# A change to a kernel

A Trainium2 kernel in raw Bass. Each change is traced through the code before it is run; then its result is given, and at the end why.

## The inputs

The reference program's inputs, by name, type and shape:

~~~text
L0_attn_x: float32 [8, 512, 128]
L0_attn_ln_w: float32 [128]
L0_attn_ln_b: float32 [128]
L0_attn_in_proj_w: float32 [772, 128]
L0_attn_conv_w: float32 [512, 4]
L0_attn_conv_b: float32 [512]
L0_attn_dt_bias: float32 [4]
L0_attn_A_log: float32 [4]
L0_attn_D: float32 [4]
L0_attn_norm_w: float32 [256]
L0_attn_out_proj_w: float32 [128, 256]
L0_ffn_w_gate: float32 [352, 128]
L0_ffn_w_up: float32 [352, 128]
L0_ffn_w_down: float32 [128, 352]
L1_attn_w_attn: float32 [384, 128]
L1_attn_b_attn: float32 [384]
L1_attn_w_proj: float32 [128, 128]
L1_attn_b_proj: float32 [128]
L1_ffn_wqkv: float32 [2, 128, 1536]
L1_ffn_q_scale: float32 [2, 64]
L1_ffn_k_scale: float32 [2, 64]
L1_ffn_wo: float32 [2, 512, 128]
L1_ffn_ln_g: float32 [2, 128]
L1_ffn_ln_b: float32 [2, 128]
L1_ffn_w1: float32 [2, 128, 682]
L1_ffn_b1: float32 [2, 682]
L1_ffn_w2: float32 [2, 341, 128]
L1_ffn_b2: float32 [2, 128]
~~~

## The kernel

This version passes the check below. Parts that the changes do not touch are left out, as marked.

~~~python
import numpy as np
from contextlib import ExitStack
import concourse.bass as bass
from concourse import mybir
F32 = mybir.dt.float32
BF16 = mybir.dt.bfloat16
U32 = mybir.dt.uint32
ALU = mybir.AluOpType
ACT = mybir.ActivationFunctionType
AX = mybir.AxisListType
P = 128
B, L, D = 8, 512, 128
TL = L // P
NT = B * TL
# ... lines 15 to 21 left out
DEPTH, H2, HD2, WIN = 2, 8, 64, 64
INNER = H2 * HD2
HID = 341
class Signal:
    def __init__(self, sem, per, depth=1):
        self.sem, self.per, self.depth = sem, per, depth
    def done(self, i, k=0, back=0):
        return i * self.per + ((self.depth - back) * self.per + k + 1)
def start(eng, *signals):
    for s in signals:
        eng.sem_inc(s.sem, s.per * s.depth)
def need(eng, s, i, k=0):
    eng.wait_ge(s.sem, s.done(i, k))
def free(eng, s, i, k=0, back=1):
    eng.wait_ge(s.sem, s.done(i, k, back))
def hold(eng, held):
    eng.sem_inc(held, 1)
# ... lines 39 to 42 left out
def mamba_phase(nc, sb, sem, g, w):
    X, MV, R, C, banks = g["X"], g["MV"], g["R"], g["consts"], g["banks"]
# ... lines 45 to 55 left out
    HT = sb("a_ht", [P, L])
# ... lines 57 to 81 left out
    S = lambda name, per: Signal(sem("a_" + name), per)
    held, ln_here = sem("a_held"), S("ln_here", 3)
    u_ready, x_u, h_ready = S("u_ready", TL), S("x_u", TL), S("h_ready", TL)
    ht_ps, ht_ready = S("ht_ps", TL), S("ht_ready", 1)
# ... lines 86 to 98 left out
    with nc.Block() as block:
        @block.vector
        def _(v):
# ... lines 102 to 112 left out
            with v.Fori(0, B) as i:
# ... lines 114 to 117 left out
                for t in range(TL):
                    j = i * TL + t
                    free(v, ht_ps, i, t)
                    v.tensor_scalar(H[:, t, :], tile2(X, j), LN[:, 0, t:t + 1], LN[:, 2, t:t + 1],
                                    ALU.subtract, ALU.mult).then_inc(h_ready.sem, 1)
                    free(v, x_u, i, t)
                    v.tensor_scalar(U[:, t, :], tile2(X, j), LN[:, 0, t:t + 1], LN[:, 1, t:t + 1],
                                    ALU.subtract, ALU.mult).then_inc(u_ready.sem, 1)
# ... lines 126 to 214 left out
        def _(p):
# ... lines 216 to 226 left out
            with p.Fori(0, B) as i:
# ... lines 228 to 251 left out
        def _(a):
            start(a, ht_ready, tap0, conv_th, z_th, sp_exp, e_ready, ex_ready, xt_ready, sq, yt_ready)
# ... lines 254 to 256 left out
            with a.Fori(0, B) as i:
                need(a, ht_ps, i, TL - 1)
                free(a, z_ps, i, TL - 1)
                a.activation(HT[:], banks[:, 4, :], ACT.Identity, bias=ln_b, scale=ln_w).then_inc(ht_ready.sem, 1)
                for b in range(4):
                    need(a, proj, i, b)
                    free(a, xc_ready, i, b)
                    a.activation(YH[:, b, :], banks[:, b, :], ACT.Identity, bias=conv_b[:, b:b + 1],
# ... lines 265 to 274 left out
                for t in range(TL):
# ... lines 276 to 286 left out
                    a.activation(XT[:, t, :], banks[:, 4 if t % 2 == 0 else 7, 0:3 * P],
                                 ACT.Identity).then_inc(xt_ready.sem, 1)
                for t in range(TL):
# ... lines 290 to 295 left out
                    a.activation(YT[:, t, :], banks[:, t % 2, 0:DI], ACT.Identity).then_inc(yt_ready.sem, 1)
        @block.tensor
        def _(pe):
            start(pe, ht_ps, proj, z_ps, seg_ps, misc_ps, xt_ps, y_ps, st_ps, yt_ps, out_ps)
            pe.wait_ge(setup, 5)
            with pe.Fori(0, B) as i:
# ... lines 302 to 305 left out
                need(pe, ht_ready, i)
                for b in range(4):
# ... lines 308 to 311 left out
                    pe.matmul(banks[:, b, :], WIN_[:, NZ + b * P:NZ + (b + 1) * P], HT[:]).then_inc(proj.sem, 1)
                for t in range(TL):
# ... lines 314 to 317 left out
                    pe.matmul(banks[:, 5 + t % 2, 0:NZ], HT[:, t * P:(t + 1) * P],
                              WIN_[:, 0:NZ]).then_inc(z_ps.sem, 1)
                for t in range(TL):
# ... lines 321 to 340 left out
                    elif t == 1:
# ... lines 342 to 384 left out
def fp4_ffn_phase(nc, sb, sem, g, w):
    X, MV, R, C, banks = g["X"], g["MV"], g["R"], g["consts"], g["banks"]
# ... lines 387 to 402 left out
    HT = sb("b_ht", [P, TL, 3 * P])
# ... lines 404 to 406 left out
    S = lambda name, per: Signal(sem("b_" + name), per)
# ... lines 408 to 414 left out
    ht_ps, ht_ready, y_ps, x_out = S("ht_ps", TL), S("ht", TL), S("y_ps", TL), S("x_out", TL)
    with nc.Block() as block:
        @block.vector
        def _(v):
            start(v, ln_here, v_ready, x_max, x_rec, x_e, x_round, g_silu, h_ready, h_max, h_rec, h_e, h_round, x_out)
            with ExitStack() as scratch:
# ... lines 421 to 438 left out
                v.tensor_tensor(wn, wn, wm, ALU.subtract).then_inc(wq, 1)
                v.wait_ge(wq, 9)
                v.tensor_tensor(blocks(raw), blocks(wn), bc(ws[:, 2, :], BLK), ALU.mult).then_inc(wq, 1)
            with v.Fori(0, B) as i:
# ... lines 443 to 446 left out
                for t in range(TL):
                    v.tensor_scalar(V[:, t * P:(t + 1) * P], tile2(X, i * TL + t), LN[:, 0, t:t + 1],
                                    LN[:, 1, t:t + 1], ALU.subtract, ALU.mult).then_inc(v_ready.sem, 1)
# ... lines 450 to 465 left out
                v.scalar_tensor_tensor(XW[:, 4, :], XW[:, 2, :], MAGIC, XW[:, 3, :], ALU.add, ALU.subtract,
# ... lines 467 to 488 left out
                for t in range(TL):
# ... lines 490 to 493 left out
                    v.scalar_tensor_tensor(HW[:, t, 3, :], HW[:, t, 2, :], MAGIC, HW[:, t, 3, :], ALU.add,
                                           ALU.subtract, reverse1=True).then_inc(h_round.sem, 1)
# ... lines 496 to 500 left out
        def _(p):
            start(p, x_scale, x_n, x_q, h_scale, h_n, h_q)
            with p.Fori(0, B) as i:
# ... lines 504 to 531 left out
        def _(a):
            start(a, x_r, xt_ready, g_th, h_r, ht_ready)
            a.preload_act_table(ACT.Exp)
            for half in range(2):
                a.wait_ge(wt_ps, half + 1)
                a.activation(WGU[:, half * FF0:(half + 1) * FF0], banks[:, half, 0:FF0],
                             ACT.Identity).then_inc(wt_ready, 1)
            a.wait_ge(wt_ps, 3)
            for k in range(3):
                a.activation(WD[0:KD[k], k, :], banks[0:KD[k], 2, k * P:(k + 1) * P],
                             ACT.Identity).then_inc(wt_ready, 1)
            with a.Fori(0, B) as i:
# ... lines 544 to 548 left out
                a.activation(XT[:], banks[:, 4, :], ACT.Identity).then_inc(xt_ready.sem, 1)
# ... lines 550 to 558 left out
                for t in range(TL):
                    need(a, ht_ps, i, t)
                    free(a, y_ps, i, t)
                    a.activation(HT[:, t, :], banks[:, 5 + t % 2, 0:3 * P], ACT.Identity).then_inc(ht_ready.sem, 1)
        @block.tensor
        def _(pe):
# ... lines 565 to 577 left out
            with pe.Fori(0, B) as i:
# ... lines 579 to 590 left out
                for t in range(TL):
                    need(pe, h_q, i, t)
                    need(pe, ht_ready, i, t - 2) if t >= 2 else free(pe, ht_ready, i, t + 2)
# ... lines 594 to 597 left out
                for t in range(TL):
                    need(pe, ht_ready, i, t)
                    need(pe, x_out, i, t - 1) if t else free(pe, x_out, i, TL - 1)
                    for k in range(3):
                        last = pe.matmul(banks[:, 7, 0:D], HT[0:KD[k], t, k * P:(k + 1) * P], WD[0:KD[k], k, :],
# ... lines 603 to 613 left out
def attention_phase(nc, sb, sem, g, w):
    X, MV, R, C, banks = g["X"], g["MV"], g["R"], g["consts"], g["banks"]
# ... lines 616 to 626 left out
    VA = [sb(f"c_va{n}", [P, TL, H1, HD1 + 1]) for n in range(2)]
    MX = sb("c_mx", [P, H1, TL])
# ... lines 629 to 638 left out
    S = lambda name, per: Signal(sem("c_" + name), per, 2)
    ln_here, v_ready, vt_ps, vt_ready = S("ln", 2), S("v", TL), S("vt_ps", TL), S("vt", 1)
    qk_ps, va_ps, qk_ready, va_ready = S("qk_ps", 2), S("va_ps", 1), S("qk", 2), S("va", 1)
# ... lines 642 to 644 left out
    s_ps, max_ready, mt_ps, mh_ready, ml_ready = (S("s_ps", 3 * H1), S("max", 3 * H1), S("mt_ps", 4), S("mh", 4),
# ... lines 646 to 648 left out
    rd_ready, on_ready, ot_ps, ot_ready = S("rd", 1), S("on", 1), S("ot_ps", TL), S("ot", 1)
# ... lines 650 to 652 left out
    with nc.Block() as block:
        @block.vector
        def _(v):
            start(v, ln_here, v_ready, part_r, va_ready, max_ready, ml_ready, o_ready, rd_ready, on_ready, x_out)
            for n in range(2):
                v.memset(QS[n][:], 0.0).then_inc(set_v, 1)
                v.memset(KS[n][:], 0.0).then_inc(set_v, 1)
                v.memset(VA[n][:], 1.0).then_inc(set_v, 1)
            v.tensor_scalar(VEC[:, 0:1], VEC[:, 0:1], HD1 ** -0.5, None, ALU.mult).then_inc(set_v, 1)
            v.wait_ge(set_v, 7)
            def normalise(i):
# ... lines 664 to 667 left out
                for t in range(TL):
                    v.tensor_scalar(V[:, t * P:(t + 1) * P], tile2(X, i * TL + t), LN[:, 0, t:t + 1],
                                    LN[:, 1, t:t + 1], ALU.subtract, ALU.mult).then_inc(v_ready.sem, 1)
            def value_copy(i, n):
                need(v, va_ps, i)
                free(v, o_ps, i, H1 - 1, back=2)
                v.tensor_copy(VA[n][:, :, :, 0:HD1],
                              banks[:, 0, :].rearrange("p (t h d) -> p t h d", t=TL, h=H1)).then_inc(va_ready.sem, 1)
            def split(i):
                need(v, part_a, i, 0)
                free(v, part_a, i, 1)
                v.tensor_tensor(REST[:], QK[:], PART[:, 0, :, :], ALU.subtract).then_inc(part_r.sem, 1)
            def split_again(i):
                need(v, part_a, i, 1)
                v.tensor_tensor(PART[:, 2, :, :], REST[:], PART[:, 1, :, :], ALU.subtract).then_inc(part_r.sem, 1)
            def maxima(i, h):
                free(v, mt_ps, i, h // 4)
                for b in range(3):
                    need(v, s_ps, i, 3 * h + b)
                    for t in HB[b]:
                        at = Q_AT[t] - 512 * b
                        last = v.tensor_reduce(MX[:, h, t:t + 1], banks[:, b, at:at + (t + 1) * P], AX.X, ALU.max)
                    last.then_inc(max_ready.sem, 1)
            def low_part(i, q):
                need(v, mh_ready, i, q)
                v.scalar_tensor_tensor(ML[:, q, :], banks[0:H1, 7, 0:P], -1.0, MH[:, q, :], ALU.mult,
                                       ALU.subtract).then_inc(ml_ready.sem, 1)
            def take_out(i, h):
                need(v, o_ps, i, h)
                free(v, on_ready, i)
                v.tensor_copy(O[:, :, h, :], banks[:, 6, 0:TL * (HD1 + 1)].rearrange("p (t d) -> p t d", t=TL))\
                    .then_inc(o_ready.sem, 1)
            def divide(i):
# ... lines 701 to 707 left out
                last.then_inc(on_ready.sem, 1)
# ... lines 709 to 712 left out
            def sequence(i, n, more):
                for s in range(H1 + LAG + 2):
# ... lines 715 to 721 left out
                    if more and s == 2:
                        normalise(i + 1)
                    if more and s == 9:
                        value_copy(i + 1, 1 - n)
                    if more and s == 10:
                        split(i + 1)
                    if more and s == 12:
# ... lines 729 to 734 left out
            with v.Fori(0, B // 2 - 1) as ii:
                for n in range(2):
                    sequence(ii * 2 + n, n, True)
            sequence(B - 2, 0, True)
            sequence(B - 1, 1, False)
        @block.scalar
        def _(a):
# ... lines 742 to 744 left out
            def turned(i):
                need(a, vt_ps, i, TL - 1)
                free(a, va_ps, i)
                a.activation(VT[:], banks[:, 0, :], ACT.Identity).then_inc(vt_ready.sem, 1)
            def parts(i):
                free(a, part_r, i, 1)
                for n in range(2):
                    need(a, qk_ps, i, n)
                    a.activation(QK[:, n, :], banks[:, 1 + n, :], ACT.Identity, bias=VEC[:, n:n + 1],
# ... lines 754 to 756 left out
                a.activation(PART[:, 0, :, :], QK[:], ACT.Identity).then_inc(part_a.sem, 1)
            def second_part(i):
                need(a, part_r, i, 0)
                a.activation(PART[:, 1, :, :], REST[:], ACT.Identity).then_inc(part_a.sem, 1)
# ... lines 761 to 769 left out
            def high_part(i, q):
                need(a, mt_ps, i, q)
                a.wait_ge(m_row[q].sem, i * 32 + 64)
                a.activation(MH[:, q, :], banks[0:H1, 7, 0:P], ACT.Identity, scale=-1.0).then_inc(mh_ready.sem, 1)
            def sequence(i, more):
                for s in range(H1 + LAG + 2):
# ... lines 776 to 779 left out
                    if more and s == 5:
                        turned(i + 1)
                    if more and s == 9:
                        parts(i + 1)
                    if more and s == 11:
                        second_part(i + 1)
                need(a, ot_ps, i, TL - 1)
                a.activation(OT[:], banks[:, 3, :], ACT.Identity).then_inc(ot_ready.sem, 1)
# ... lines 788 to 790 left out
            with a.Fori(0, B // 2 - 1) as ii:
                for n in range(2):
                    sequence(ii * 2 + n, True)
            sequence(B - 2, True)
            sequence(B - 1, False)
        @block.sync
        def _(sp):
# ... lines 798 to 805 left out
            def stack(i, n):
# ... lines 807 to 810 left out
                for j, (qp, kp) in enumerate(PAIRS):
                    rows = slice(HD1 * j, HD1 * (j + 1))
                    for dst, part, c in ((QS[n], qp, 0), (KS[n], kp, 1)):
                        sp.dma_start(dst[rows, :, :], spill[n][part, c].rearrange("(h d) t -> d h t", d=HD1))\
# ... lines 815 to 823 left out
            def sequence(i, n, more):
                for q in range(4):
                    max_row(i, q, n)
                    if more and q == 2:
                        stack(i + 1, 1 - n)
            stack(0, 0)
            with sp.Fori(0, B // 2 - 1) as ii:
                for n in range(2):
                    sequence(ii * 2 + n, n, True)
            sequence(B - 2, 0, True)
            sequence(B - 1, 1, False)
# ... lines 835 to 839 left out
        def _(pe):
            start(pe, vt_ps, qk_ps, va_ps, s_ps, mt_ps, t_ps, o_ps, ot_ps, y_ps)
            pe.wait_ge(set_d, 32)
            def turn(i):
                free(pe, va_ready, i)
# ... lines 845 to 847 left out
            def project(i):
# ... lines 849 to 856 left out
            def scores(i, n, h):
                for b in range(3):
                    need(pe, max_ready, i, 3 * (h - 1) + b) if h else free(pe, max_ready, i, 3 * (H1 - 1) + b)
# ... lines 860 to 866 left out
                    last.then_inc(s_ps.sem, 1)
            def turn_max(i, q):
                need(pe, max_ready, i, 12 * q + 11)
                need(pe, ml_ready, i, q - 1) if q else free(pe, ml_ready, i, 3)
                pe.transpose(banks[0:H1, 7, 0:P], MX[:, 4 * q:4 * q + 4, :].rearrange("p h t -> p (h t)"),
                             ident).then_inc(mt_ps.sem, 1)
# ... lines 873 to 883 left out
            def values(i, n, h):
                need(pe, p_ready, i, 3 * h + 2)
                need(pe, o_ready, i, h - 1) if h else free(pe, o_ready, i, H1 - 1)
                for qt in range(TL):
                    for kt in range(qt + 1):
                        at = K_AT[kt] + (qt - kt) * P
                        last = pe.matmul(banks[:, 6, qt * (HD1 + 1):(qt + 1) * (HD1 + 1)], PT[h % 2][:, at:at + P],
                                         VA[n][:, kt, h, :], start=kt == 0, stop=kt == qt)
                last.then_inc(o_ps.sem, 1)
            def sequence(i, n, more):
                need(pe, va_ready, i)
                need(pe, stacked, i, stacked.per - 1)
                for s in range(H1 + LAG + 2):
                    if s < H1:
                        scores(i, n, s)
                    if s >= 4 and s % 4 == 0 and s // 4 <= 4:
                        turn_max(i, s // 4 - 1)
# ... lines 901 to 904 left out
                    if more and s == 5:
                        need(pe, max_ready, i, 3 * s)
                        turn(i + 1)
                        need(pe, vt_ready, i + 1)
                    if more and s == 9:
                        need(pe, max_ready, i, 3 * s + 2)
                        project(i + 1)
                        need(pe, qk_ready, i + 1, 1)
                        need(pe, va_ready, i + 1)
                need(pe, on_ready, i)
# ... lines 915 to 925 left out
            project(0)
            with pe.Fori(0, B // 2 - 1) as ii:
                for n in range(2):
                    sequence(ii * 2 + n, n, True)
            sequence(B - 2, 0, True)
            sequence(B - 1, 1, False)
SPAN = WIN + P
KH = [P, P, HID - 2 * P]
LAYER = {}
for _name, _width in (("wqkv", 3 * INNER), ("wo", 4 * D), ("w1", 2 * HID), ("w2", 3 * D), ("ln_g", 1), ("ln_b", 1),
                      ("b1", 6), ("q_scale", HD2), ("k_scale", HD2), ("b2", D)):
# ... lines 937 to 964 stand in the diff
    MASK, ROT, SEL = w["masks"], w["rotary"], w["selectors"]
    identb, band_q0, band_q, band_k = MASK[:, 0, :], MASK[:, 3:5, :], MASK[:, 5:7, :], MASK[:, 7:9, :]
    W = sb("d_w", [P, LAYER_WIDTH])
    TAB = sb("d_tab", [P, 4, TL, HD2])
    Y = sb("d_y", [P, NT, D])
    YS = sb("d_ys", [P, TL, D])
    HT = sb("d_ht", [P, L])
    SQ = sb("d_sq", [P, 2 * INNER])
    SS = sb("d_ss", [P, 3, TL, 2 * H2])
    QA = sb("d_qa", [P, 2, 2 * INNER])
    QB = sb("d_qb", [P, 2, 2 * INNER])
    QN = sb("d_qn", [P, TL, 2 * INNER])
    VA = sb("d_va", [P, TL, H2, HD2 + 1])
    QT = sb("d_qt", [P, 4, L])
    KZ = sb("d_kz", [P, H2, WIN + L])
    QTB = sb("d_qtb", [P, 4, L], BF16)
    KZB = sb("d_kzb", [P, H2, WIN + L], BF16)
    MX = sb("d_mx", [P, TL, H2])
    MB = sb("d_mb", [P, TL, 2, H2])
    MHB = sb("d_mhb", [P, TL, H2], BF16)
    MLB = sb("d_mlb", [P, TL, H2], BF16)
    MR = sb("d_mr", [P, L], BF16)
    PT = sb("d_pt", [P, 3, H2, SPAN])
    RD = sb("d_rd", [P, TL, H2])
    ON = sb("d_on", [P, 2, INNER])
    OT = sb("d_ot", [P, 2, INNER])
# ... lines 991 to 998 left out
    wqkv, w1 = W[:, LAYER["wqkv"]], W[:, LAYER["w1"]]
    wo = W[:, LAYER["wo"]].rearrange("p (c n) -> p c n", c=4)
    w2 = W[:, LAYER["w2"]].rearrange("p (c n) -> p c n", c=3)
    b1, b2 = W[:, LAYER["b1"]], W[:, LAYER["b2"]]
    held_pe, held_sp = sem("d_held_pe"), sem("d_held_sp")
    held_v, held_p, fill, fill_p, yinit = (sem("d_held_v"), sem("d_held_p"), sem("d_fill"), sem("d_fill_p"),
                                           sem("d_yinit"))
    w_in, tabs, added = sem("d_w_in"), sem("d_tabs"), sem("d_added")
    S = lambda name, per: Signal(sem("d_" + name), per)
    staged = S("staged", 1)
    ht_ps, ht_ready, qk_ps = S("ht_ps", 1), S("ht", 2), S("qk_ps", TL)
    squares, ss_ready, rotated = S("squares", TL), S("ss", TL), S("rotated", TL)
# ... lines 1011 to 1017 stand in the diff
    rr_eps, rr_ready, hn_ready, hn_ps, hnt_ready = S("rr_eps", 1), S("rr", 1), S("hn", TL), S("hn_ps", 1), S("hnt", 1)
    g_ps, a_ps, gl_ready, gg_ready, b2_ready = S("g_ps", 3), S("a_ps", 3), S("gl", 3), S("gg", 3), S("b2", 1)
    y2_ps, y2_ready = S("y2_ps", 1), S("y2", 1)
    def heads(ap, n):
        return ap.rearrange("p (h d) -> p h d", h=n)
    def for_heads(ap, n):
        return ap.unsqueeze(1).to_broadcast([ap.shape[0], n, ap.shape[1]])
    def pair(*step):
        return 4 + 2 * PAIR[step]
    def of_sequence(s):
        return Y[:, bass.ds(s * TL, TL), :]
    with nc.Block() as block:
        @block.vector
        def _(v):
            start(v, staged, ss_ready, rotated, max_ready, m_low, rd_ready, on_ready, y1_ready, st_ready, ag_ready, hn_ready,
                  gg_ready, y2_ready)
            v.memset(HS[0:1, 0, WIN:D], 0.0).then_inc(fill, 1)
            v.memset(KZ[:], 0.0).then_inc(fill, 1)
            v.tensor_tensor(Y[:], X[:], bc(MV[:, :, 0], D), ALU.subtract).then_inc(yinit, 1)
# ... lines 1037 to 1040 left out
            def rotary_tables(l):
# ... lines 1042 to 1052 left out
            def turn_in(i, s):
                free(v, ht_ps, i)
                v.tensor_copy(YS[:], of_sequence(s)).then_inc(staged.sem, 1)
            def project(i, s, t):
                need(v, squares, i, t)
                v.tensor_reduce(SS[:, 0, t, :], heads(SQ[:], 2 * H2), AX.X, ALU.add).then_inc(ss_ready.sem, 1)
                need(v, qk_ready, i, t - 2) if t >= 2 else free(v, qk_ready, i, t + 2)
                for c in range(2):
                    src = heads(banks[:, 1 + c, :], H2)
                    a_, b_ = (heads(q[:, t % 2, c * INNER:(c + 1) * INNER], H2) for q in (QA, QB))
                    v.tensor_tensor(a_, src, for_heads(TAB[:, 2 * c, t, :], H2), ALU.mult)
                    v.tensor_tensor(b_[:, :, 0:32], src[:, :, 32:64],
                                    for_heads(TAB[:, 2 * c + 1, t, 0:32], H2), ALU.mult)
                    last = v.tensor_tensor(b_[:, :, 32:64], src[:, :, 0:32],
                                           for_heads(TAB[:, 2 * c + 1, t, 32:64], H2), ALU.mult)
                last.then_inc(rotated.sem, 1)
            def scores(i, s, t, b):
                at = pair("scores", t, b)
                need(v, s_ps, i, 2 * t + b)
# ... lines 1072 to 1088 stand in the diff
                o = banks[:, at:at + 2, 0:4 * (HD2 + 1)].rearrange("p b (h d) -> p b h d", h=4)
                v.reciprocal(RD[:, t, :].rearrange("p (b h) -> p b h", b=2), o[:, :, :, HD2])\
                    .then_inc(rd_ready.sem, 1)
                need(v, rd_ready, i, t)
                need(v, ot_ps, i, t - 2) if t >= 2 else free(v, ot_ps, i, t + 2)
                for b in range(2):
                    last = v.tensor_tensor(heads(ON[:, t % 2, b * 256:(b + 1) * 256], 4), o[:, b, :, 0:HD2],
                                           bc(RD[:, t, 4 * b:4 * b + 4], HD2), ALU.mult)
                last.then_inc(on_ready.sem, 1)
            def out(i, s, t):
# ... lines 1099 to 1105 stand in the diff
                need(v, st_ready, i, TL - 1)
# ... lines 1107 to 1112 stand in the diff
                    v.tensor_scalar(HN[:, t, :], HS[:, t, :], AG[:, t, 0:1], RR[:, 1, t:t + 1], ALU.subtract,
                                    ALU.mult).then_inc(hn_ready.sem, 1)
            def hidden(i, s, k):
                need(v, a_ps, i, k)
                need(v, gl_ready, i, k)
                free(v, y2_ps, i)
                v.scalar_tensor_tensor(GG[0:KH[k], k, :], banks[0:KH[k], pair("hidden", k) + 1, :],
                                       b1[0:KH[k], k:k + 1], GL[0:KH[k], k, :], ALU.add,
                                       ALU.mult).then_inc(gg_ready.sem, 1)
            def down(i, s):
                need(v, y2_ps, i)
                need(v, b2_ready, i)
# ... lines 1125 to 1132 stand in the diff
        def _(p):
            start(p, floor, rn_ready, summed, qk_ready, half_ready, rr_eps, rr_ready, b2_ready)
            p.memset(KZB[:], 0.0).then_inc(fill_p, 1)
            p.memset(VA[:], 1.0).then_inc(fill_p, 1)
            p.memset(HT[:], 0.0).then_inc(fill_p, 1)
            p.memset(MR[:], 0.0).then_inc(fill_p, 1)
            p.wait_ge(yinit, 2)
            def project(i, s, t):
                need(p, ss_ready, i, t)
                hold(p, held_p)
                p.tensor_scalar(SS[:, 1, t, :], SS[:, 0, t, :], 1e-24, None, ALU.max).then_inc(floor.sem, 1)
                need(p, floor, i, t)
                p.tensor_tensor(SS[:, 2, t, :], SS[:, 1, t, :], g["mhalf"][:, 0:2 * H2], ALU.pow)\
                    .then_inc(rn_ready.sem, 1)
                need(p, rotated, i, t)
                p.tensor_tensor(QA[:, t % 2, :], QA[:, t % 2, :], QB[:, t % 2, :], ALU.add).then_inc(summed.sem, 1)
                need(p, rn_ready, i, t)
                need(p, summed, i, t)
                free(p, kt_ps, i, t)
                p.tensor_tensor(heads(QN[:, t, :], 2 * H2), heads(QA[:, t % 2, :], 2 * H2),
                                bc(SS[:, 2, t, :], HD2), ALU.mult).then_inc(qk_ready.sem, 1)
            def turn_q(i, s, t):
                need(p, qt_ready, i, t)
                free(p, s_ps, i, 2 * TL - 1)
# ... lines 1157 to 1163 stand in the diff
                p.tensor_scalar(RR[:, 0, :], AG[:, :, 1], EPS, None, ALU.add).then_inc(rr_eps.sem, 1)
                need(p, rr_eps, i)
                p.tensor_tensor(RR[:, 1, :], RR[:, 0, :], g["mhalf"][:, 0:TL], ALU.pow).then_inc(rr_ready.sem, 1)
                need(p, shifted, i, 47)
# ... lines 1168 to 1174 stand in the diff
            sp.wait_ge(fill, 2)
            with sp.Fori(0, DEPTH) as l:
                sp.wait_ge(y2_ready.sem, l * B + 1)
                hold(sp, held_sp)
                sp.dma_start(W[:], w["d_w"][bass.ds(l, 1), :, :].rearrange("a p n -> (a p) n")).then_inc(w_in, 16)
                with sp.Fori(0, B) as s:
                    i = l * B + s
                    need(sp, y1_ready, i, TL - 1)
                    hold(sp, held_sp)
                    free(sp, hn_ready, i, TL - 1)
                    hold(sp, held_sp)
# ... lines 1186 to 1190 left out
        def _(a):
            start(a, ht_ready, squares, va_ready, qt_ready, kz_ready, mr_ready, p_ready, ot_ready, hnt_ready, gl_ready)
            a.wait_ge(fill, 2)
            a.wait_ge(fill_p, 4)
            def turn_in(i, s):
                need(a, ht_ps, i)
                a.activation(HT[0:64, :], banks[0:64, 0, :], ACT.Identity).then_inc(ht_ready.sem, 1)
                a.activation(HT[64:P, 1:L], banks[64:P, 0, 0:L - 1], ACT.Identity).then_inc(ht_ready.sem, 1)
            def project(i, s, t):
                need(a, qk_ps, i, t)
                need(a, ss_ready, i, t - 1) if t else free(a, ss_ready, i, TL - 1)
                a.activation(SQ[:].rearrange("p (b n) -> p b n", b=2), banks[:, 1:3, :],
                             ACT.Square).then_inc(squares.sem, 1)
# ... lines 1204 to 1210 stand in the diff
                free(a, t_ps, i, 2 * TL - 1)
                free(a, half_ready, i, TL - 1)
                a.activation(QT[:, :, t * P:(t + 1) * P], banks[:, 0, :].rearrange("p (c t) -> p c t", c=4),
                             ACT.Identity).then_inc(qt_ready.sem, 1)
            def turn_k(i, s, t):
                ks = slice(WIN + t * P, WIN + (t + 1) * P)
                need(a, kt_ps, i, t)
                free(a, t_ps, i, 2 * TL - 1)
                for half in range(2):
# ... lines 1220 to 1226 stand in the diff
                a.activation(MR[0:2 * H2, :], banks[0:2 * H2, pair("turn_max"), :], ACT.Identity)\
                    .then_inc(mr_ready.sem, 1)
            def weigh(i, s, t, b):
                n = SPAN if t < TL - 1 else P
                at = pair("weigh", t, b)
                need(a, t_ps, i, 2 * t + b)
                need(a, o_ps, i, t - 2) if t == 3 else free(a, o_ps, i, TL - 1)
                a.activation(PT[:, t % 3, 4 * b:4 * b + 4, 0:n].rearrange("p (c h) q -> p c h q", c=2),
                             banks[:, at:at + 2, 0:2 * SPAN].rearrange("p c (h q) -> p c h q", h=2)[:, :, :, 0:n],
                             ACT.Exp).then_inc(p_ready.sem, 1)
            def turn_o(i, s, t):
                need(a, ot_ps, i, t)
                need(a, y1_ps, i, t - 2) if t >= 2 else free(a, y1_ps, i, t + 2)
                a.activation(OT[:, t % 2, :], banks[:, pair("turn_o", t), :], ACT.Identity).then_inc(ot_ready.sem, 1)
            def norm(i, s):
                need(a, hn_ps, i)
                a.activation(HNT[:], banks[:, pair("norm"), :], ACT.Identity, bias=W[:, LAYER["ln_b"]],
                             scale=W[:, LAYER["ln_g"]]).then_inc(hnt_ready.sem, 1)
            def hidden(i, s, k):
                need(a, g_ps, i, k)
                free(a, gg_ready, i, k)
                a.activation(GL[0:KH[k], k, :], banks[0:KH[k], pair("hidden", k), :], ACT.Gelu,
                             bias=b1[0:KH[k], 3 + k:4 + k]).then_inc(gl_ready.sem, 1)
            layers(a, dict(turn_in=turn_in, project=project, value=value, turn_q=turn_q, turn_k=turn_k,
                           turn_max=turn_max, weigh=weigh, turn_o=turn_o, norm=norm, hidden=hidden), lambda l: None)
        @block.tensor
        def _(pe):
            start(pe, ht_ps, qk_ps, qt_ps, kt_ps, v_ps, s_ps, mt_ps, t_ps, o_ps, ot_ps, y1_ps, hn_ps, g_ps, a_ps, y2_ps)
            pe.wait_ge(fill, 2)
            pe.wait_ge(fill_p, 4)
            def weights_in(l):
                pe.wait_ge(w_in, l * 16 + 16)
                hold(pe, held_pe)
            def turn_in(i, s):
                free(pe, qt_ready, i, TL - 1)
                need(pe, staged, i)
                for t in range(TL):
                    last = pe.transpose(banks[:, 0, t * P:(t + 1) * P], YS[:, t, :], ident)
                last.then_inc(ht_ps.sem, 1)
            def project(i, s, t):
                need(pe, ht_ready, i, 1)
                if t:
# ... lines 1269 to 1285 stand in the diff
                need(pe, qt_ready, i, t - 1) if t else need(pe, ht_ready, i, 1)
                for c in range(4):
                    last = pe.transpose(banks[:, 0, c * P:(c + 1) * P], QN[:, t, c * P:(c + 1) * P], ident)
# ... lines 1289 to 1309 stand in the diff
                              for_heads(band, 2), start=True, stop=False)
                    for e in range(2):
                        h = 4 * b + 2 * c + e
                        last = pe.matmul(banks[:, at + c, e * SPAN:(e + 1) * SPAN],
                                         QTB[:, h // 2, t * P:(t + 1) * P], KZB[:, h, t * P:t * P + SPAN],
# ... lines 1315 to 1322 stand in the diff
                last.then_inc(mt_ps.sem, 1)
            def weigh(i, s, t, b):
# ... lines 1325 to 1332 stand in the diff
                    need(pe, p_ready, i, 2 * t - 1) if b == 0 else need(pe, on_ready, i, t - 2)
                band = band_k.rearrange("p a b -> p (a b)")[:, 0:n]
                for c in range(2):
                    pe.matmul(banks[:, at + c, 0:2 * SPAN].rearrange("p (h q) -> p h q", h=2)[:, :, 0:n], identb,
                              for_heads(band, 2), start=True, stop=False)
                    for e in range(2):
                        h = 4 * b + 2 * c + e
                        out_ = banks[:, at + c, e * SPAN:e * SPAN + n]
                        pe.matmul(out_, SEL[:, h, :], MR[:, t * P:t * P + n], start=False, stop=False)
                        last = pe.matmul(out_, KZ[:, h, WIN + t * P:WIN + (t + 1) * P],
                                         QT[:, h // 2, t * P:t * P + n], start=False, stop=e == 1)
                last.then_inc(t_ps.sem, 1)
            def attend(i, s, t):
                at = pair("attend", t)
                need(pe, p_ready, i, 2 * t + 1)
                need(pe, p_ready, i, 2 * t + 2) if t < 3 else need(pe, on_ready, i, 2)
                for h in range(H2):
                    c = (h % 4) * (HD2 + 1)
                    last = pe.matmul(banks[:, at + h // 4, c:c + HD2 + 1], PT[:, t % 3, h, 0:P], VA[:, t, h, :],
                                     start=True, stop=True)
                    if t:
                        last = pe.matmul(banks[0:64, at + h // 4, c:c + HD2 + 1], PT[:, (t - 1) % 3, h, P:SPAN],
                                         VA[:, t - 1, h, :], start=False, stop=True, skip_group_check=True)
                last.then_inc(o_ps.sem, 1)
            def turn_o(i, s, t):
# ... lines 1358 to 1367 stand in the diff
                last.then_inc(ot_ps.sem, 1)
            def out(i, s, t):
                need(pe, ot_ready, i, t)
                for c in range(4):
# ... lines 1372 to 1390 stand in the diff
                need(pe, gg_ready, i, 2)
                for t in range(TL):
                    for k in range(3):
# ... lines 1394 to 1402 stand in the diff
    stats, aggr, power = sem(tag + "_stats"), sem(tag + "_aggr"), sem(tag + "_power")
    held, moved = sem(tag + "_held"), sem(tag + "_moved")
    with nc.Block() as block:
        @block.vector
        def _(v):
            with v.Fori(0, B) as i:
                for t in range(TL):
                    v.bn_stats(BN[:, t, :], tile2(X, i * TL + t)).then_inc(stats, 1)
                v.wait_ge(stats, i * TL + TL)
                hold(v, held)
# ... lines 1413 to 1418 left out
        def _(p):
            p.wait_ge(moved, B)
# ... lines 1421 to 1423 left out
def build(nc, dram, out, phases):
    with ExitStack() as ctx:
# ... lines 1426 to 1429 left out
        g = {"X": sb("x", [P, NT, D]), "MV": sb("mv", [P, NT, 2]), "R": sb("r", [P, 2, NT]), "BN": sb("bn", [P, TL, 6]), "BA": sb("ba", [P, TL, 2]),
             "mhalf": sb("mhalf", [P, NT]), "magic": sb("magic", [P, 1]),
             "zero": sb("zero", [P, 1]), "consts": sb("consts_sb", [P, 4, P]),
             "banks": ctx.enter_context(nc.psum_tensor("banks", [P, 8, 512], F32))}
# ... lines 1434 to 1463 left out
        for n, (phase, stats) in enumerate(phases):
            with ExitStack() as inner:
# ... lines 1466 to 1469 left out
                if stats:
# ... lines 1471 to 1483 left out
def kernel(**inputs):
# ... lines 1485 to 1490 left out
    out = nc.dram_tensor("out", (B, L, D), F32, kind="ExternalOutput").ap()
# ... lines 1492 to 1494 left out
def layout(inputs):
    a = {k: np.asarray(v) for k, v in inputs.items()}
    rows = lambda *v: np.ascontiguousarray(np.broadcast_to(np.concatenate(v), (P, sum(len(x) for x in v))))
# ... lines 1498 to 1505 left out
    o["a_row"] = rows(a["L0_attn_dt_bias"], a["L0_attn_A_log"], a["L0_attn_D"])
# ... lines 1507 to 1519 left out
    f = {k: a["L1_ffn_" + k] for k in ("wqkv", "wo", "w1", "w2", "ln_g", "ln_b", "b1", "b2", "q_scale", "k_scale")}
    o["d_w"] = np.stack([np.concatenate(
        [f["wqkv"][n], blk(f["wo"][n], 4), f["w1"][n], blk(f["w2"][n], 3), f["ln_g"][n][:, None],
# ... lines 1523 to 1528 left out
def rotary():
    f = np.float32
    half = np.arange(0, HD2, 2, dtype=f)
    freqs = np.arange(L, dtype=f)[:, None] * (f(1) / f(10000) ** (half / f(HD2)))[None, :]
    base = (half + f(0.4 * HD2)) / f(1.4 * HD2)
    scale = base[None, :] ** ((np.arange(L, dtype=f) - f(L // 2)) / f(WIN // 2))[:, None]
    cos, sin, scale = (np.concatenate([m, m], 1) for m in (np.cos(freqs), np.sin(freqs), scale))
    sin[:, :HD2 // 2] *= -1
    t = np.stack([cos * scale * 8, sin * scale * 8, cos / scale, sin / scale]).astype(f)
    return np.ascontiguousarray(t.reshape(4, TL, P, HD2).transpose(2, 0, 1, 3))
def selectors():
    s = np.zeros((P, H2, P))
    for h in range(H2):
        s[h, h] = s[H2 + h, h] = 1
# ... lines 1543 to 1551 left out
~~~

## The check

Each version is built for the chip and then run in the instruction-level simulator with its race detector on. The run must end, and the outputs must be finite and agree with the reference within bounds. A version can fail by a data race, a semaphore race, a deadlock, NaN or inf, wrong values, a read of memory that it has not written, or a refusal by the build. The simulator fills memory that was never written with NaN and refuses most reads of bytes that still belong to an earlier tile.

## Change 1, to the kernel above

~~~diff
--- before.py
+++ after.py
@@ -937,28 +937,28 @@
     _at = max((s.stop for s in LAYER.values()), default=0)
     LAYER[_name] = slice(_at, _at + _width)
 LAYER_WIDTH = LAYER["b2"].stop
-FRONT = ("turn_in", "project", "turn_q", "turn_k", "value")
-ORDER = [("scores", 0, 0), ("scores", 0, 1), ("turn_in",), ("scores", 1, 0), ("scores", 1, 1), ("project", 0),
-         ("scores", 2, 0), ("scores", 2, 1), ("scores", 3, 0), ("scores", 3, 1), ("turn_max",), ("project", 1),
-         ("weigh", 0, 0), ("weigh", 0, 1), ("weigh", 1, 0), ("weigh", 1, 1), ("attend", 0), ("project", 2),
-         ("weigh", 2, 0), ("weigh", 2, 1), ("attend", 1), ("project", 3), ("weigh", 3, 0), ("weigh", 3, 1),
-         ("attend", 2), ("turn_q", 0), ("turn_o", 0), ("turn_k", 0), ("out", 0), ("attend", 3), ("turn_o", 1),
-         ("value", 0), ("out", 1), ("turn_o", 2), ("turn_q", 1), ("out", 2), ("turn_o", 3), ("turn_k", 1),
-         ("out", 3), ("value", 1), ("turn_q", 2), ("turn_k", 2), ("value", 2), ("value", 3), ("norm",),
-         ("turn_q", 3), ("hidden", 0), ("hidden", 1), ("hidden", 2), ("turn_k", 3), ("down",)]
+FRONT = ("turn_in", "project", "turn_q", "turn_k", "value", "scores", "turn_max")
+ORDER = [("turn_in",), ("weigh", 0, 0), ("project", 0), ("weigh", 0, 1), ("weigh", 1, 0), ("weigh", 1, 1),
+         ("attend", 0), ("project", 1), ("weigh", 2, 0), ("weigh", 2, 1), ("attend", 1), ("project", 2),
+         ("weigh", 3, 0), ("weigh", 3, 1), ("attend", 2), ("turn_q", 0), ("turn_o", 0), ("project", 3), ("out", 0),
+         ("attend", 3), ("turn_o", 1), ("turn_q", 1), ("out", 1), ("turn_o", 2), ("value", 0), ("out", 2),
+         ("turn_o", 3), ("turn_q", 2), ("out", 3), ("turn_k", 0), ("value", 1), ("turn_k", 1), ("scores", 0, 0),
+         ("scores", 0, 1), ("value", 2), ("turn_k", 2), ("scores", 1, 0), ("scores", 1, 1), ("stats",),
+         ("turn_q", 3), ("turn_k", 3), ("scores", 2, 0), ("scores", 2, 1), ("norm",), ("scores", 3, 0),
+         ("scores", 3, 1), ("hidden", 0), ("turn_max",), ("hidden", 1), ("hidden", 2), ("value", 3), ("down",)]
 PAIRED = ("scores", "turn_max", "weigh", "attend", "turn_o", "norm", "hidden", "down")
 PAIR = {step: n % 2 for n, step in enumerate(step for step in ORDER if step[0] in PAIRED)}
 def take(steps, i, s, front=True, back=True):
     for name, *k in ORDER:
         if name in steps and (front if name in FRONT else back):
             steps[name](i + 1, s + 1, *k) if name in FRONT else steps[name](i, s, *k)
-def layers(eng, steps, layer_start):
+def layers(eng, steps, layer_start, last_steps=None):
     with eng.Fori(0, DEPTH) as l:
         layer_start(l)
         take(steps, l * B - 1, -1, back=False)
         with eng.Fori(0, B - 1) as s:
             take(steps, l * B + s, s)
-        take(steps, l * B + (B - 1), B - 1, front=False)
+        take(last_steps or steps, l * B + (B - 1), B - 1, front=False)
 def local_phase(nc, sb, sem, g, w):
     X, MV, R, C, banks = g["X"], g["MV"], g["R"], g["consts"], g["banks"]
     ident = C[:, 0, :]
@@ -1011,7 +1011,7 @@
     floor, rn_ready, summed, qk_ready = S("floor", TL), S("rn", TL), S("summed", TL), S("qk", TL)
     qt_ps, kt_ps, v_ps = S("qt_ps", TL), S("kt_ps", TL), S("v_ps", TL)
     qt_ready, kz_ready, half_ready, va_ready = S("qt", TL), S("kz", TL), S("half", TL), S("va", TL)
-    s_ps, max_ready, m_high, m_low = S("s_ps", 2 * TL), S("max", 2 * TL), S("m_high", TL), S("m_low", 3 * TL)
+    s_ps, max_ready, m_high, m_low = S("s_ps", 2 * TL), S("max", 2 * TL), S("m_high", TL), S("m_low", 3)
     mt_ps, mr_ready, t_ps, p_ready = S("mt_ps", 1), S("mr", 1), S("t_ps", 2 * TL), S("p", 2 * TL)
     o_ps, rd_ready, on_ready, ot_ps, ot_ready = S("o_ps", TL), S("rd", TL), S("on", TL), S("ot_ps", TL), S("ot", TL)
     y1_ps, y1_ready, shifted, st_ready, ag_ready = S("y1_ps", TL), S("y1", TL), S("shifted", 48), S("st", TL), S("ag", TL)
@@ -1072,17 +1072,15 @@
                 v.tensor_reduce(MX[:, t, 4 * b:4 * b + 4].rearrange("p (b h) -> p b h", b=2),
                                 banks[:, at:at + 2, 0:2 * SPAN].rearrange("p b (h k) -> p b h k", h=2),
                                 AX.X, ALU.max).then_inc(max_ready.sem, 1)
-                if b == 0:
-                    return
-                need(v, max_ready, i, 2 * t + 1)
-                v.tensor_scalar(MHB[:, t, :], MX[:, t, :], -1.0, None, ALU.mult).then_inc(m_low.sem, 1)
-                need(v, m_low, i, 3 * t)
-                v.scalar_tensor_tensor(MLB[:, t, :], MX[:, t, :], -1.0, MHB[:, t, :], ALU.mult,
-                                       ALU.subtract).then_inc(m_low.sem, 1)
+            def turn_max(i, s):
+                need(v, max_ready, i, 2 * TL - 1)
+                v.tensor_scalar(MHB[:], MX[:], -1.0, None, ALU.mult).then_inc(m_low.sem, 1)
+                need(v, m_low, i, 0)
+                v.scalar_tensor_tensor(MLB[:], MX[:], -1.0, MHB[:], ALU.mult, ALU.subtract).then_inc(m_low.sem, 1)
                 free(v, mt_ps, i)
-                v.tensor_copy(MB[:, t, 0, :], MHB[:, t, :])
-                need(v, m_low, i, 3 * t + 1)
-                v.tensor_copy(MB[:, t, 1, :], MLB[:, t, :]).then_inc(m_low.sem, 1)
+                v.tensor_copy(MB[:, :, 0, :], MHB[:])
+                need(v, m_low, i, 1)
+                v.tensor_copy(MB[:, :, 1, :], MLB[:]).then_inc(m_low.sem, 1)
             def attend(i, s, t):
                 at = pair("attend", t)
                 need(v, o_ps, i, t)
@@ -1099,7 +1097,7 @@
                 need(v, y1_ps, i, t)
                 yt = tile2(Y, s * TL + t)
                 v.tensor_tensor(yt, banks[:, pair("turn_o", t) + 1, 0:D], yt, ALU.add).then_inc(y1_ready.sem, 1)
-            def norm(i, s):
+            def stats(i, s):
                 need(v, shifted, i, 47)
                 for t in range(TL):
                     v.bn_stats(ST[:, t, :], HS[:, t, :]).then_inc(st_ready.sem, 1)
@@ -1107,6 +1105,7 @@
                 hold(v, held_v)
                 for t in range(TL):
                     v.bn_aggr(AG[:, t, :], ST[:, t, :]).then_inc(ag_ready.sem, 1)
+            def norm(i, s):
                 need(v, rr_ready, i)
                 free(v, hn_ps, i)
                 for t in range(TL):
@@ -1125,8 +1124,8 @@
                 ys = of_sequence(s)
                 v.tensor_tensor(ys, banks[:, pair("down"), :].rearrange("p (t d) -> p t d", t=TL), ys,
                                 ALU.add).then_inc(y2_ready.sem, 1)
-            layers(v, dict(turn_in=turn_in, project=project, scores=scores, attend=attend, out=out, norm=norm,
-                           hidden=hidden, down=down), rotary_tables)
+            layers(v, dict(turn_in=turn_in, project=project, scores=scores, turn_max=turn_max, attend=attend,
+                           out=out, stats=stats, norm=norm, hidden=hidden, down=down), rotary_tables)
             need(v, y2_ready, DEPTH * B - 1)
             v.tensor_tensor(X[:], X[:], Y[:], ALU.add).then_inc(added, 1)
         @block.gpsimd
@@ -1157,7 +1156,7 @@
                 hold(p, held_p)
                 ts = slice(t * P, (t + 1) * P)
                 p.tensor_copy(QTB[:, :, ts], QT[:, :, ts]).then_inc(half_ready.sem, 1)
-            def norm(i, s):
+            def stats(i, s):
                 need(p, ag_ready, i, TL - 1)
                 free(p, hn_ready, i, TL - 1)
                 hold(p, held_p)
@@ -1168,7 +1167,7 @@
                 hold(p, held_p)
                 ys = of_sequence(s)
                 p.tensor_tensor(ys, ys, for_heads(b2, TL), ALU.add).then_inc(b2_ready.sem, 1)
-            layers(p, dict(project=project, turn_q=turn_q, norm=norm), lambda l: None)
+            layers(p, dict(project=project, turn_q=turn_q, stats=stats), lambda l: None)
         @block.sync
         def _(sp):
             sp.sem_inc(shifted.sem, 48)
@@ -1204,7 +1203,7 @@
             def value(i, s, t):
                 need(a, v_ps, i, t)
                 free(a, o_ps, i, TL - 1)
-                a.activation(VA[:, t, :, 0:HD2], heads(banks[:, 3 - t % 2, :], H2),
+                a.activation(VA[:, t, :, 0:HD2], heads(banks[:, 3, :], H2),
                              ACT.Identity).then_inc(va_ready.sem, 1)
             def turn_q(i, s, t):
                 need(a, qt_ps, i, t)
@@ -1220,7 +1219,7 @@
                     rows = slice(64 * half, 64 * half + 64)
                     for dst in (KZ, KZB):
                         last = a.activation(dst[rows, half::2, ks],
-                                            banks[rows, 1, :].rearrange("p (c t) -> p c t", c=4), ACT.Identity)
+                                            banks[rows, 1 + t % 2, :].rearrange("p (c t) -> p c t", c=4), ACT.Identity)
                 last.then_inc(kz_ready.sem, 1)
             def turn_max(i, s):
                 need(a, mt_ps, i)
@@ -1269,17 +1268,13 @@
                     need(pe, rotated, i, t - 1)
                 else:
                     free(pe, kz_ready, i, TL - 1)
-                    free(pe, va_ready, i, TL - 1)
                 for c in range(2):
                     last = pe.matmul(banks[:, 1 + c, :], HT[:, t * P:(t + 1) * P], wqkv[:, c * INNER:(c + 1) * INNER])
                 last.then_inc(qk_ps.sem, 1)
             def value(i, s, t):
-                if t >= 2:
-                    need(pe, va_ready, i, t - 2)
-                else:
-                    free(pe, va_ready, i, 2)
-                    need(pe, rotated, i, TL - 1)
-                pe.matmul(banks[:, 3 - t % 2, :], HT[:, t * P:(t + 1) * P], wqkv[:, 2 * INNER:3 * INNER])\
+                need(pe, ht_ready, i, 1)
+                need(pe, va_ready, i, t - 1) if t else free(pe, va_ready, i, TL - 1)
+                pe.matmul(banks[:, 3, :], HT[:, t * P:(t + 1) * P], wqkv[:, 2 * INNER:3 * INNER])\
                     .then_inc(v_ps.sem, 1)
             def turn_q(i, s, t):
                 need(pe, qk_ready, i, t)
@@ -1289,21 +1284,21 @@
                 last.then_inc(qt_ps.sem, 1)
             def turn_k(i, s, t):
                 need(pe, qk_ready, i, t)
-                need(pe, kz_ready, i, t - 1) if t else need(pe, rotated, i, TL - 1)
+                need(pe, kz_ready, i, t - 2) if t >= 2 else need(pe, rotated, i, TL - 1)
                 for c in range(4):
-                    last = pe.transpose(banks[:, 1, c * P:(c + 1) * P],
+                    last = pe.transpose(banks[:, 1 + t % 2, c * P:(c + 1) * P],
                                         QN[:, t, INNER + c * P:INNER + (c + 1) * P], ident)
                 last.then_inc(kt_ps.sem, 1)
             def scores(i, s, t, b):
                 at = pair("scores", t, b)
                 need(pe, half_ready, i, t)
                 need(pe, kz_ready, i, t)
-                if t:
-                    need(pe, max_ready, i, 2 * (t - 1) + b)
-                elif b == 0:
-                    free(pe, gg_ready, i, 2)
+                if t == 0:
+                    free(pe, y1_ready, i, 2 + b)
+                elif t == 3 and b == 1:
+                    free(pe, hnt_ready, i)
                 else:
-                    free(pe, y2_ready, i)
+                    need(pe, max_ready, i, 2 * (t - 1) + b + (t == 3))
                 band = (band_q if t else band_q0).rearrange("p a b -> p (a b)")[:, 0:SPAN]
                 for c in range(2):
                     pe.matmul(banks[:, at + c, 0:2 * SPAN].rearrange("p (h k) -> p h k", h=2), identb,
@@ -1315,8 +1310,8 @@
                                          start=False, stop=e == 1)
                 last.then_inc(s_ps.sem, 1)
             def turn_max(i, s):
-                need(pe, m_low, i, 3 * TL - 1)
-                need(pe, max_ready, i, 2 * TL - 2)
+                need(pe, m_low, i, 2)
+                need(pe, max_ready, i, 2 * TL - 1)
                 for t in range(TL):
                     last = pe.transpose(banks[0:2 * H2, pair("turn_max"), t * P:(t + 1) * P],
                                         MB[:, t, :, :].rearrange("p a h -> p (a h)"), ident)
@@ -1325,8 +1320,8 @@
                 n = SPAN if t < TL - 1 else P
                 at = pair("weigh", t, b)
                 need(pe, mr_ready, i)
-                if t == 0 and b == 0:
-                    need(pe, max_ready, i, 2 * TL - 1)
+                if t == 0:
+                    free(pe, gg_ready, i, 2) if b == 0 else free(pe, y2_ready, i)
                 elif t == 1:
                     need(pe, p_ready, i, b)
                 elif t > 1:
@@ -1358,10 +1353,10 @@
                 need(pe, on_ready, i, t)
                 if t == 0:
                     need(pe, p_ready, i, 2 * TL - 1)
-                elif t % 2:
-                    need(pe, y1_ready, i, (t - 1) // 2)
+                elif t == 2:
+                    need(pe, on_ready, i, TL - 1)
                 else:
-                    need(pe, on_ready, i, TL - 1)
+                    need(pe, y1_ready, i, t // 2)
                 for c in range(4):
                     last = pe.transpose(banks[:, pair("turn_o", t), c * P:(c + 1) * P],
                                         ON[:, t % 2, c * P:(c + 1) * P], ident)
@@ -1372,19 +1367,21 @@
                     last = pe.matmul(banks[:, pair("turn_o", t) + 1, 0:D], OT[:, t % 2, c * P:(c + 1) * P],
                                      wo[:, c, :], start=c == 0, stop=c == 3)
                 last.then_inc(y1_ps.sem, 1)
-            def norm(i, s):
-                need(pe, y1_ready, i, TL - 2)
+            def norm(i, s, more=True):
                 need(pe, hn_ready, i, TL - 1)
+                need(pe, max_ready, i + 1, TL) if more else need(pe, y1_ready, i, TL - 2)
                 for t in range(TL):
                     last = pe.transpose(banks[:, pair("norm"), t * P:(t + 1) * P], HN[:, t, :], ident)
                 last.then_inc(hn_ps.sem, 1)
-            def hidden(i, s, k):
+            def hidden(i, s, k, more=True):
                 at = pair("hidden", k)
                 need(pe, hnt_ready, i)
                 if k == 0:
-                    need(pe, y1_ready, i, TL - 1)
-                elif k == 2:
+                    need(pe, max_ready, i + 1, TL + 2) if more else need(pe, y1_ready, i, TL - 1)
+                elif k == 1:
                     need(pe, gg_ready, i, 0)
+                elif more:
+                    need(pe, mr_ready, i + 1)
                 pe.matmul(banks[0:KH[k], at, :], w1[:, HID + k * P:HID + k * P + KH[k]], HNT[:]).then_inc(g_ps.sem, 1)
                 pe.matmul(banks[0:KH[k], at + 1, :], w1[:, k * P:k * P + KH[k]], HNT[:]).then_inc(a_ps.sem, 1)
             def down(i, s):
@@ -1394,9 +1391,11 @@
                         last = pe.matmul(banks[:, pair("down"), t * P:(t + 1) * P], GG[0:KH[k], k, t * P:(t + 1) * P],
                                          w2[0:KH[k], k, :], start=k == 0, stop=k == 2)
                 last.then_inc(y2_ps.sem, 1)
-            layers(pe, dict(turn_in=turn_in, project=project, value=value, turn_q=turn_q, turn_k=turn_k,
-                            scores=scores, turn_max=turn_max, weigh=weigh, attend=attend, turn_o=turn_o, out=out,
-                            norm=norm, hidden=hidden, down=down), weights_in)
+            steps = dict(turn_in=turn_in, project=project, value=value, turn_q=turn_q, turn_k=turn_k,
+                         scores=scores, turn_max=turn_max, weigh=weigh, attend=attend, turn_o=turn_o, out=out,
+                         norm=norm, hidden=hidden, down=down)
+            alone = dict(norm=lambda i, s: norm(i, s, False), hidden=lambda i, s, k: hidden(i, s, k, False))
+            layers(pe, steps, weights_in, steps | alone)
 def norm_stats(nc, sb, sem, g, tag):
     X, MV, R = g["X"], g["MV"], g["R"]
     BN, BA = g["BN"], g["BA"]
~~~

### Trace

1. Hunks, in order.
- ORDER is rearranged; `scores` and `turn_max` join FRONT, so they run for i+1; a back step `stats` appears. PAIR parities change (pair 0 is banks 4-5, pair 1 is banks 6-7). `layers` gains `last_steps`.
- `m_low` drops from 3*TL to 3 per trip.
- DVE: the per-t split of MX moves into one `turn_max`; `norm` divides into `stats` and `norm`.
- GpSimd: `norm` is renamed `stats`.
- ACT: `value` reads bank 3 only; `turn_k` reads bank `1 + t % 2`.
- PE: waits in `project`, `value`, `turn_k`, `scores`, `turn_max`, `weigh`, `turn_o`, `norm` and `hidden` change; `alone` serves the last trip.

2. PAIR by hand, paired steps numbered in ORDER: w00 0, w01 1, w10 2, w11 3, a0 4, w20 5, w21 6, a1 7, w30 8, w31 9, a2 10, o0 11, a3 12, o1 13, o2 14, o3 15, s00 16, s01 17, s10 18, s11 19, s20 20, s21 21, norm 22, s30 23, s31 24, h0 25, turn_max 26, h1 27, h2 28, down 29. The pair is the parity.

3. Does every pair reuse wait for its last reader? First half of the order:
- w00 (pair 0) follows h2: `free(pe, gg_ready, i, 2)`. w01 (pair 1) follows down: `free(pe, y2_ready, i)`.
- w10 and w11 wait p 0 and p 1. a0 follows w10: p 2, given by `2 * t + 2`.
- w20 follows w11: `2 * t - 1` = 3. w21 follows a0: on 0. a1 follows w20: p 4. w30 follows w21: p 5. w31 follows a1: on 1. a2 follows w30: p 6.
- o0 follows w31: p 7. a3 follows a2: on 2. o1 follows o0 and out 0: `y1_ready, t // 2` = 0. o2 follows a3: on 3. o3 follows o1 and out 1: y1 1.
All match.

4. Second half, where front index i+1 mixes with back index i.
- s00 follows out 2: `free(pe, y1_ready, i, 2 + b)` called with i+1 means trip i, y1 2. s01 follows out 3: y1 3.
- s10, s11, s20, s21 wait max 0, 1, 2, 3.
- norm (pair 0) follows s20, max 4: `max_ready, i + 1, TL` names exactly that.
- s30 (pair 1) follows s21, max 5: 2*2+0+1 = 5.
- s31 follows norm: `free(pe, hnt_ready, i)` gives hnt of trip i.
- h0 follows s30, max 6: TL + 2. turn_max follows s31: max 7. h1 follows h0: gg 0. h2 follows turn_max: mr of i+1. down follows h1: gg 1, behind its wait for gg 2.

5. Do these waits hold in the front-only pass opening a layer? s00 and s01 there follow the previous layer's h2 and down, while their y1 waits are old. PE first passes `pe.wait_ge(w_in, l * 16 + 16)`, and the sync engine loads W only after `y2_ready.sem, l * B + 1`, the completion of the last down. That closes pairs 0 and 1. s31 then follows s20 with a stale hnt wait; s30, earlier on PE, waited max 5, and DVE is strict FIFO, so max 4 is done. w00 and w01 then follow turn_max and s30: `need(pe, mr_ready, i)` covers both, since turn_max waited max 7.

6. The last trip of a layer has no front. norm follows out 2: y1 TL-2 = 2. h0 follows out 3: y1 3. h1 waits gg 0. h2 follows norm: `need(pe, hnt_ready, i)`. `steps | alone` passes `(i, s)` and `(i, s, k)`, as `take` calls them.

7. Banks 0 to 3. project 0 needs banks 1 and 2 free of turn_k 2 (bank 1) and turn_k 3 (bank 2): `free(pe, kz_ready, i, TL - 1)`. turn_k 0 and 1 wait rotated 3; 2 and 3 wait kz 0 and 1; both engines use `1 + t % 2`. Removing the va wait from project would matter only if value used bank 2; it now uses bank 3 alone, and t = 0 waits the former trip's va 3. Closed.

8. value 3 now sits near the end. Is HT overwritten under it? ACT writes HT after `need(a, ht_ps, i)`; the transposes behind ht_ps follow value 3 on PE, and the Trainium skill states that matmuls complete in program order. Is VA[:, 3] ready for attend 3? No va wait is printed, but ACT runs value 3 before the next weigh, and attend waits p_ready. ACT is strict FIFO by the skill. VA is overwritten only after `free(a, o_ps, i, TL - 1)`.

9. MR and the maxima. ACT writes MR for i+1 after mt_ps, which on PE follows every weigh of trip i. DVE `turn_max` waits max 7, writes MHB (m_low 1st), waits index 0, writes MLB (2nd), waits `free(v, mt_ps, i)`, copies, waits index 1, copies (3rd). PE waits index 2, which is 3 increments after a start of 3. The first MB copy has no increment but precedes the counted one on DVE. `MB[:, :, 0, :]` is [P, 4, 8], as is MHB. MX is rewritten by scores 0 of the next trip, behind DVE's own waits for m_low index 0 and index 1, which cover both reads of MX.

10. Other buffers. QT and KZ for i+1 are written after `free(a, t_ps, i, 2 * TL - 1)`, so trip i's weighs are over; KZB's former scores precede those weighs. QTB waits `free(p, s_ps, i, 2 * TL - 1)`. QN is freed by kt_ps; turn_q t still precedes turn_k t for every t. AG read in DVE `norm` is ordered through rr_ready, which follows ag_ready. Y gets b2 after shifted 47, and down waits b2_ready.

11. A cycle? DVE attend 2 needs ot 0: PE reaches o0 after a2 and turn_q 0, which needs only qk 0 and ht. DVE project 3 follows attend 2, and PE project 3 follows o0. DVE attend 3 needs ot 1; o1 needs on 1 and y1 0, and DVE out 0 precedes attend 3. DVE `stats` needs shifted, which needs only y1 3 and older hn. GpSimd `stats` before turn_q 3 delays s30, but rr needs only ag. PE norm needs hn, after DVE scores 2,1, whose PE half is earlier. h0 precedes turn_max on PE, DVE and ACT alike. w21 needs on 0, behind DVE project 0, whose squares ACT gives before w01. No cycle appears.

12. Start counts: `free` at i = 0 meets y1, gg, y2, max, hnt, va and kz, all in printed `start` lists. The arithmetic on values is unchanged.

13. Forecast: no fault is found. The riskiest access is s31 writing banks 4-5 next to norm, closed by `free(pe, hnt_ready, i)` in the steady trip and by the max 5 wait of s30 in the opening pass. Some doubt remains for how the detector treats order through a queue alone.

Verdict before the run: it passes the check (chance of passing: 86 in 100).

### Result

The version passed the check.

## Why change 1 passed

A near version failed with a data race:

~~~text
PsumBankConflict: PSUM bank conflict (core 0): PE WRITE(banks) and the earlier DVE READ(banks) both use PSUM bank 6, partitions 0-31, and nothing orders them: the earlier instruction is DVE instruction #2427 and engine PE is only synchronized with DVE instructions through #2426.
Prior Instruction I-7188 : DVE TensorReduce wait:S[d_s_ps]>=R[DVE_tmp_7185] out=[dt.float32@d_mx_set+20:[[32, 128], [1, 4]]] in=[dt.float32@banks_set+3072:[[4096, 128], [512, 2], [192, 2], [1, 192]]] op=AluOpType.max axis=AxisListType.X  update:S[d_max]++1
[cut]
~~~

From that version to this one:

~~~diff
--- before.py
+++ after.py
@@ -1299,5 +1299,5 @@
                     free(pe, hnt_ready, i)
                 else:
-                    need(pe, max_ready, i, 2 * (t - 1) + b)
+                    need(pe, max_ready, i, 2 * (t - 1) + b + (t == 3))
                 band = (band_q if t else band_q0).rearrange("p a b -> p (a b)")[:, 0:SPAN]
                 for c in range(2):
~~~

The place where the near version breaks is the reuse of pair 1, banks 6-7, by scores 3,0. In the new `ORDER`, scores 2,1 is paired step 21, `norm` is 22 and scores 3,0 is 23, so scores 3,0 overwrites the banks that DVE reduced for scores 2,1. That reduction is max index 5.

The added term gives 2 * (3 - 1) + 0 + 1 = 5 in `need(pe, max_ready, i, 2 * (t - 1) + b + (t == 3))`. The near version, without it, waits for index 4, the reduction of scores 2,0.

The message fits. The unordered DVE instruction #2427 is a `max` reduction writing `d_mx_set+20` (2 * 8 + 4, so t = 2, b = 1) and reading `banks_set+3072` (6 * 512, bank 6). PE is ordered only through #2426. The message's shown part does not print the PE instruction, but the changed term takes effect only for t = 3, b = 0, which is the wait of scores 3,0.

The failing pass is likely the front-only one. In a steady trip PE `norm` first waits `need(pe, hn_ready, i, TL - 1)`, and DVE issues that work after its scores 2,1; the front-only pass has no `norm`.

The deciding rule, that PE and DVE must not share a bank unordered, is in the message. The Trainium skill's PSUM page says the chip raises `PSUM_COLLISION` instead of arbitrating. The near version on a chip: not run.

The trace in hindsight. The forecast was right. Step 4 decided it: "s30 (pair 1) follows s21, max 5: 2*2+0+1 = 5" is exactly the index that the near version lacks. Recounting the pair parities and the waits of steps 2 to 6 gives the same values, and step 13 names the max 5 wait in the opening pass, though there it is for s31 on banks 4-5 and not for s30 on banks 6-7, where the near version failed.

Step 11 has one false phrase: "rr needs only ag". GpSimd `stats` also waits `free(p, hn_ready, i, TL - 1)`, the former trip's hn; this adds no cycle. Its claim on `shifted` rests partly on left-out sync lines. Step 12 lists max among the signals that `free` meets, but the printed code of this phase waits for max by `need` alone; max is in the `start` list, so nothing depends on the slip.

The pass settles, for the simulator, that no cycle stops the run.

To carry over. When a reordered step list assigns PSUM banks by alternating parity, recompute for each step which earlier step last used its pair and check that its wait, or an earlier wait of the same engine, covers that reader, also in the pass that runs only part of the list.
